# A change to a kernel

A Trainium2 kernel in raw Bass. Each change is traced through the code before it is run; then its result is given, and at the end why.

## The inputs

From the reference program:

~~~python
kernel_name = 'mk_metaformer_d1_conv_nchw768_r4_ed4381'
~~~

The reference program's inputs, by name, type and shape:

~~~text
x: float32 [8, 192, 16, 16]
L0_conv_Wq: float32 [192, 192]
L0_conv_Wk: float32 [192, 192]
L0_conv_Wv: float32 [192, 192]
L0_conv_Wo_w: float32 [192, 192]
L0_conv_Wo_b: float32 [192]
L0_conv_rel_pos_bias: float32 [12, 225]
L0_conv_rel_coords: int32 [64, 64]
L0_ffn_gate_w: float32 [192, 6]
L0_ffn_gate_b: float32 [6]
L0_ffn_w1: float32 [6, 192, 768]
L0_ffn_b1: float32 [6, 768]
L0_ffn_w2: float32 [6, 768, 192]
L0_ffn_b2: float32 [6, 192]
~~~

## The kernel

This version passes the check below. Parts that the changes do not touch are left out, as marked.

~~~python
import concourse.bass as bass
from concourse import mybir
from contextlib import ExitStack
import numpy as np
B, C, IMG = 8, 192, 16
WIN = 8
L = WIN * WIN
NH, HD = 12, 16
P = 128
N = B * IMG * IMG
NT = N // P
CH = C // 2
PAIRS = CH // (2 * HD)
E, F = 6, 768
FT = F // P
NREL = (2 * WIN - 1) ** 2
CAP = N + P
PADROW = E * CAP
NBLK = (2 * N + E * (P - 1)) // P
ROW = C + 2
SKIP = 1 << 20
EP = 8
PART = 3
PLACE = (0, 2, 1)
REST = C - P
NCH = 2 * E
EARLY = [("rest", 0), ("down", 0), ("rest", 1), ("down", 1), ("rest", 2), ("down", 2), ("rest", 3), ("down", 3),
# ... lines 28 to 30 left out
NPART = 2 * E + NCH
HW_F = F // 2
APART = (3, 5, 7, 9, 11, 13)
RC = 512
NSTEP = L * L // RC
MS = RC // L
GM = 14
NGRP = -(-L // GM)
# ... lines 39 to 45 stand in the diff
                  ("relrow", 2)):
    _at[_name] = (_n, _n + _w)
    _n += _w
NCONST = _n
def constants():
# ... lines 51 to 55 left out
    put("ident", np.eye(P))
    put("before", p[:, None] < p[None, :])
    put("parity", (p[:, None] // HD) % 2 == np.arange(2)[None, :])
# ... lines 59 to 127 stand in the diff
        gw_m = [xg[:, 0, CH:CG], xg[:, 1, 0:EP]]
        wo_c = [[pT[0:CH, 2 * n + k, 0:CH + k] for k in range(2)] for n in range(2)]
        crdi = qT[0:L, 0, 0:L].bitcast(i32)
        crdf = qT[0:L, 0, L:2 * L]
        crdc = qT[0:L, 1, 0:L // 2].bitcast(bf16)
# ... lines 133 to 136 left out
        padrow = row[1][1]
        rowin = [row[n][0] for n in range(2)]
# ... lines 139 to 143 left out
        seen = sb("seen", [P, E], bf16)
        slot_p = sb("slot_p", [P, 2, E])
# ... lines 146 to 169 stand in the diff
            a, b = (up_ps[:, 0, :], up_ps[:, 1, :]) if t.last() else (bank7, bank[3])
            return a[:, 0:3 * P], b[:, 0:3 * P]
        def gathered(m):
            g = m // GM
            at = up_ps[:, g, :] if g < 4 else bank[2][:, :]
# ... lines 175 to 177 left out
        def bank_y(par):
            return bank[1 + 2 * par]
# ... lines 180 to 185 left out
        ident = cst[:, slice(*_at["ident"])]
        before = cst[:, slice(*_at["before"])]
# ... lines 188 to 192 left out
        s_crd, s_gwl, s_wol, s_ones, s_eye = (sem(n) for n in ("s_crd", "s_gwl", "s_wol", "s_ones", "s_eye"))
        p_mean, v_gwm, p_woc, v_woc, p_wom, v_wom = (sem(n) for n in ("p_mean", "v_gwm", "p_woc", "v_woc", "p_wom", "v_wom"))
        s_xin = [sem("s_xin0"), sem("s_xin1")]
        s_raw1 = [sem("s_raw10"), sem("s_raw11")]
        s_raw2 = [sem("s_raw20"), sem("s_raw21")]
        s_set, s_rel, s_apart = sem("s_set"), sem("s_rel"), sem("s_apart")
        s_parts, s_rows = sem("s_parts"), sem("s_rows")
        s_cast, p_crd, p_bc, s_hot, p_gat, s_bias = (sem(n) for n in ("s_cast", "p_crd", "p_bc", "s_hot", "p_gat", "s_bias"))
        s_hi, s_lo = sem("s_hi"), sem("s_lo")
# ... lines 202 to 211 left out
        s_scat = [sem("s_scat0"), sem("s_scat1")]
        p_tot, v_tab, v_gate, a_gate, s_pad = (sem(n) for n in ("p_tot", "v_tab", "v_gate", "a_gate", "s_pad"))
        s_rowin = [sem("s_rowin0"), sem("s_rowin1")]
        p_bx, p_up, p_hT, p_dn = (sem(n) for n in ("p_bx", "p_up", "p_hT", "p_dn"))
        a_hi, a_gelu, a_ylow = (sem(n) for n in ("a_hi", "a_gelu", "a_ylow"))
# ... lines 217 to 222 stand in the diff
        s_out = sem("s_out")
        FIRST, LAST = -2, NT + 2
# ... lines 225 to 233 left out
            def after(self, k):
                return not self.fixed or self.n >= k
# ... lines 236 to 246 stand in the diff
        block = ctx.enter_context(nc.Block())
        @block.sync
        def _(sp):
            def load_x(t):
                if not t.there():
                    return
                if t.after(2):
                    sp.wait_ge(p_x, t.n - 1)
# ... lines 255 to 264 stand in the diff
                kind, m = EARLY[n]
                if m >= 2:
                    sp.wait_ge(s_lo, EARLY.index((kind, m - 2)) + 1)
                if kind == "rest":
# ... lines 269 to 290 left out
                load_early(n)
            load_x(Tile(0, 3))
# ... lines 293 to 299 stand in the diff
                    if isinstance(i, int) and i == 0:
                        sp.wait_ge(s_lo, EARLY.index(("down", 2)) + 1)
                    else:
                        sp.wait_ge(s_lo, NEARLY + 2 * i - 1)
                    load_down(DOWN0 + i, 0)
                if r == 1 and (not isinstance(i, int) or i < E):
                    if isinstance(i, int) and i == 0:
                        sp.wait_ge(s_lo, EARLY.index(("rest", 4)) + 1)
                    else:
                        sp.wait_ge(s_lo, NEARLY + 2 * i)
                    load_first(i)
            for s in range(0, 3):
# ... lines 312 to 318 stand in the diff
            with sp.Fori(LOOP_A, E - 1) as i:
                slot_(i, 0)
# ... lines 321 to 326 left out
            def load_rows(b, par):
                if not isinstance(b, int) or b >= 2:
                    sp.wait_ge(v_ring, b - 1)
                at = sp.value_load(off_i[0:1, bass.ds(b, 1)], min_val=0, max_val=PADROW)
                if isinstance(b, int) and b == 0:
# ... lines 332 to 346 stand in the diff
                sp.dma_start(back[:, 2 * b:2 * b + 2, :], made_v[b]).then_inc(s_back[b], 16)
            for b in range(B):
                sp.wait_ge(a_z, b + 1)
                sp.dma_start(out_v[b], oc[b]).then_inc(s_out, 16)
            sp.wait_ge(s_out, 16 * B)
        @block.gpsimd
        def _(pool):
            def rstd_of(t, ready, mv_, veps_, rstd_, g_v, g_r, eps):
                if not t.there():
                    return
                wait_apart(pool, ready, t.n + 1)
                pool.tensor_scalar(veps_[:, :], mv_[:, 1:2], eps, None, ALU.add).then_inc(g_v, 1)
# ... lines 359 to 369 stand in the diff
                                   w2s[:, bass.ds(c * (FT // 2), FT // 2), 0:C].bitcast(f32), ALU.subtract).then_inc(s_lo, 1)
            def early_lo(n):
                pool.wait_ge(s_hi, n + 1)
                kind, m = EARLY[n]
                if kind == "rest":
# ... lines 375 to 417 left out
            for s in range(NT, LAST + 1):
                slot_(s // 2, s % 2)
# ... lines 420 to 440 stand in the diff
            for k, a in enumerate((0, NREL - P)):
                act.dma_start(relraw[:, k, :], relT[a:a + P, :]).then_inc(s_const, 16)
# ... lines 443 to 491 left out
            def slot_(i, r):
# ... lines 493 to 512 left out
                    second_row(old)
                if now.fixed and now.n == 0:
# ... lines 515 to 522 stand in the diff
            def down_hi(c, par):
                act.activation(w2s[:, bass.ds(c * (FT // 2), FT // 2), 0:C], raw2[par][:, :, :], ACT.Copy).then_inc(s_hi, 1)
            def early_hi(n):
# ... lines 526 to 532 stand in the diff
            for n in range(2):
# ... lines 534 to 549 left out
            def gelu(b):
# ... lines 551 to 582 stand in the diff
            act.wait_ge(v_gate, 3)
            second_apart(APART[0])
            for b in range(B):
                if b + 1 < len(APART):
# ... lines 587 to 591 left out
        def _(dve):
            dve.memset(ones_f, 1.0)
            dve.memset(gw[:, :, E:EP], 0.0).then_inc(s_ones, 1)
            dve.memset(ones[:, :], 1.0)
# ... lines 596 to 602 stand in the diff
                    dve.memset(row[n][k][:, C:ROW], 0.0)
            dve.memset(gb[:, E:EP], NEG).then_inc(s_set, 1)
# ... lines 605 to 619 left out
            def rel_part(k):
                of = relrest[k - 2] if k >= 2 else relraw
# ... lines 622 to 628 left out
            for k in range(2):
                ins = dve.scalar_tensor_tensor(out=gw_m[k], in0=up_ps[0:CH, 3, 0:EP], scalar=-1.0 / C, in1=gw[:, k, :],
# ... lines 631 to 639 left out
            def bias_of(g):
                a, b = g * GM, min(L, (g + 1) * GM)
                at = up_ps[:, g, :] if g < 4 else bank[2][:, :]
# ... lines 643 to 815 left out
            def then(ins):
                step[0] += 1
                ins.then_inc(v_tab, 1)
                dve.wait_ge(v_tab, step[0])
            dve.wait_ge(s_table, 16)
            dve.wait_ge(p_tot, 1)
            dve.tensor_tensor(upto_f[:, :], bank[0][0:1, 0:E], region[0:1, :], ALU.subtract)
# ... lines 823 to 845 stand in the diff
            dve.wait_ge(v_gate, 1)
            dve.reciprocal(gates[:, 0, :], gtmp[:, :]).then_inc(v_gate, 1)
            dve.wait_ge(v_gate, 2)
            dve.tensor_tensor(gates[:, 1, :], gates[:, 1, :], gates[:, 0, :], ALU.mult).then_inc(v_gate, 1)
            dve.memset(xe[REST:REST + 2, :].bitcast(f32), 1.0)
            def x_parts(b, par):
                dve.wait_ge(p_bx, b + 1)
# ... lines 853 to 870 stand in the diff
                    dve.wait_ge(s_made[par], 16 * turn)
# ... lines 872 to 894 stand in the diff
                        dve.wait_ge(s_back[t // 2], 16)
# ... lines 896 to 911 left out
        def _(pe):
            def mm(o, a, b_, start=True, stop=True):
                return pe.matmul(o, a, b_, start=start, stop=stop)
# ... lines 915 to 958 left out
            def exponentials(t):
# ... lines 960 to 970 left out
                for x_ in range(NH // 2):
                    o = banks_pT(t)[x_ // 3][:, (x_ % 3) * P:(x_ % 3 + 1) * P]
                    at = 4 * (x_ % PAIRS) + 2 * (x_ // PAIRS)
# ... lines 974 to 985 left out
            def project(t, pieces=range(4)):
# ... lines 987 to 990 left out
                for piece in pieces:
                    w_sb, half = (wq, wk)[piece // 2], piece % 2
# ... lines 993 to 1098 left out
            for m in range(2):
                for k in range(2):
                    at = (2 * m + k) * P
# ... lines 1102 to 1119 left out
            def expert(b):
                return pe.value_load(exp_i[0:1, bass.ds(b, 1)], min_val=0, max_val=E - 1)
            def rows_in(b, par, done):
                pe.wait_ge(s_rowin[par], done)
                if not isinstance(b, int) or b >= 1:
                    pe.wait_ge(v_bx, b)
# ... lines 1126 to 1141 stand in the diff
                    pe.wait_ge(v_lo, 2 * b)
                for f in range(FT):
                    ins = pe.transpose(up_ps[:, 2 + f // 3, (f % 3) * P:(f % 3 + 1) * P], hid[:, f * P:(f + 1) * P], ident)
                ins.then_inc(p_hT, 1)
            def down(b, par, e):
                if not isinstance(b, int) or b >= 2:
                    pe.wait_ge(v_yrow, b - 1)
                at2 = e * (FT * 2 * C)
                w2f = w2s[:, :, :].rearrange("p a c -> p (a c)")
# ... lines 1151 to 1158 stand in the diff
            pe.wait_ge(s_lo, NPART)
            pe.wait_ge(s_rows, 16 * 2)
            e_now = expert(0)
# ... lines 1162 to 1181 stand in the diff
                parts = [z[t % 4]]
                if t not in APART:
                    pe.wait_ge(v_z, t + 1 - sum(u < t for u in APART))
# ... lines 1185 to 1195 left out
def kernel(x, L0_conv_Wq, L0_conv_Wk, L0_conv_Wv, L0_conv_Wo_w, L0_conv_Wo_b, L0_conv_rel_pos_bias,
# ... lines 1197 to 1199 left out
    c, table, places = constants()
# ... lines 1201 to 1213 left out
~~~

## The check

Each version is built for the chip and then run in the instruction-level simulator with its race detector on. The run must end, and the outputs must be finite and agree with the reference within bounds. A version can fail by a data race, a semaphore race, a deadlock, NaN or inf, wrong values, a read of memory that it has not written, or a refusal by the build. The simulator fills memory that was never written with NaN and refuses most reads of bytes that still belong to an earlier tile.

## Change 1, to the kernel above

~~~diff
--- before.py
+++ after.py
@@ -39,7 +39,13 @@
 NLOAD = 6
 CG = C // 2 + EP
 CW = C + EP
-TABLE = 11
+TABLE = 18
+SING, PAIR = 7, 15
+NUNIT = SING + PAIR
+PIECE = 3
+PW = F // PIECE
+WIDE = 2 * P
+STAGES = 10464
 _at = {}
 _n = 0
 for _name, _w in (("ident", P), ("before", P), ("parity", 2), ("experts", 2 * E), ("region", E),
@@ -59,69 +65,85 @@
     put("experts", np.tile(np.arange(E), 2)[None, :])
     put("region", (np.arange(E) * CAP)[None, :])
     put("relrow", np.stack([p, np.where(p >= 2 * P - NREL, p + NREL - P, -1)], 1))
-    table = np.concatenate([np.repeat(np.arange(NBLK), E), (np.arange(E)[None, :] <= np.arange(E)[:, None]).reshape(-1),
-                            np.arange(NBLK) * P]).astype(np.float32)[None, :]
+    unit = np.concatenate([np.arange(SING), np.arange(PAIR)])
+    table = np.concatenate([np.repeat(unit, E), (np.arange(E)[None, :] <= np.arange(E)[:, None]).reshape(-1),
+                            unit * np.repeat([P, WIDE], [SING, PAIR])]).astype(np.float32)[None, :]
     place = 2 * (p[:, None, None] + P * np.arange(NT)[None, :, None]) + np.arange(2)[None, None, :]
     places = np.concatenate([place.reshape(P, 2 * NT), np.full((P, 1), SKIP)], 1).astype(np.int32)
     return c, table, places
-def program(nc, x, wqT, wkT, wvT, woT, wo_b, relT, coords, gate_w, gate_b, w1, b1, w2, b2,
+def program(nc, x, wqT, wkT, wvT, woT, wo_b, relT, coords, gate_w, gate_b, w1_in, b1, w2_in, b2,
             const_d, table_d, place_d, out):
     f32, f32r, i32, u32 = mybir.dt.float32, mybir.dt.float32r, mybir.dt.int32, mybir.dt.uint32
     bf16 = mybir.dt.bfloat16
     ALU, ACT, AX = mybir.AluOpType, mybir.ActivationFunctionType, mybir.AxisListType
     NEG = -3.0e38
-    routed = nc.dram_tensor("routed", [PADROW + P, ROW], f32, kind="Internal").ap()
+    routed = nc.dram_tensor("routed", [PADROW + WIDE, ROW], f32, kind="Internal").ap()
     made = nc.dram_tensor("made", [2 * N, C], f32, kind="Internal").ap()
     with ExitStack() as ctx:
-        def sb(name, shape, dt=f32):
-            return ctx.enter_context(nc.sbuf_tensor(name, shape, dt))
+        def sb(name, shape, dt=f32, stage=ctx):
+            return stage.enter_context(nc.sbuf_tensor(name, shape, dt))
         def sem(name):
             return ctx.enter_context(nc.semaphore(name))
         cst = sb("cst", [P, NCONST])
         places = sb("places", [P, 2 * NT + 1], i32)
-        wq, wk, wv = (sb(n, [CH, 2, C]) for n in ("wq", "wk", "wv"))
-        wo = sb("wo", [CH + 1, 2, 2 * CG])
-        gw = sb("gw", [CH, 2, EP])
-        xg = sb("xg", [CH, 2, CG])
         gb, lg = sb("gb", [P, EP]), sb("lg", [P, EP])
-        w1h, w1m, w1l = (sb(n, [P, E, F], f32r) for n in ("w1h", "w1m", "w1l"))
-        w1e = sb("w1e", [REST + 2, E, F], f32r)
+        w1 = sb("w1all", [P, E, PIECE, 4, PW], f32r)
+        w1h, w1l, w1m = (w1[:, :, :, n, :] for n in range(3))
+        w1e = w1[0:REST + 2, :, :, 3, :]
         w2s = sb("w2s", [P, E * FT, 2 * C], f32r)
         b2all = sb("b2all", [P, E * C])
-        raw1 = [sb(f"raw1_{n}", [P, F]) for n in range(2)]
-        raw2 = [sb(f"raw2_{n}", [P, FT // 2, C]) for n in range(2)]
-        bias = sb("bias", [P, 2, NH, L], bf16)
-        eye = sb("eye", [P, P], bf16)
         ones = sb("ones", [P, P], bf16)
-        earlier = sb("earlier", [P, P], bf16)
         arena = sb("arena", [P, 4 * RC])
-        c_block = arena[0:1, 3 * RC:3 * RC + NBLK * E].rearrange("p (a b) -> p a b", a=NBLK)
-        c_upto = arena[0:1, 3 * RC + NBLK * E:3 * RC + NBLK * E + E * E].rearrange("p (a b) -> p a b", a=E)
-        c_row = arena[0:1, 3 * RC + (NBLK + E) * E:3 * RC + (NBLK + E) * E + NBLK]
-        c_all = arena[0:1, 3 * RC:3 * RC + (NBLK + E) * E + NBLK]
-        split = sb("split", [P, 4 * RC], f32r)
-        hTh = split[:, 0:F].rearrange("p (f t) -> p f t", f=FT)
-        hTl = split[:, F:2 * F].rearrange("p (f t) -> p f t", f=FT)
+        c_block = arena[0:1, 3 * RC:3 * RC + NUNIT * E].rearrange("p (a b) -> p a b", a=NUNIT)
+        c_upto = arena[0:1, 3 * RC + NUNIT * E:3 * RC + NUNIT * E + E * E].rearrange("p (a b) -> p a b", a=E)
+        c_row = arena[0:1, 3 * RC + (NUNIT + E) * E:3 * RC + (NUNIT + E) * E + NUNIT]
+        c_all = arena[0:1, 3 * RC:3 * RC + (NUNIT + E) * E + NUNIT]
         ytok = sb("ytok", [P, NT, 2 * CG])
-        b1raw = b2all[0:E, 0:F]
-        b1parts = [w1l[0:E, E - 1 - k, :] for k in range(2)]
-        xin = [sb("xin", [CH, 2, P]), arena[0:CH, RC:RC + 2 * P].rearrange("p (k n) -> p k n", k=2)]
-        xpad = sb("xpad", [P, ROW])
+        with ExitStack() as attention:
+            def early(name, shape, dt=f32):
+                return sb(name, shape, dt, attention)
+            wq, wk, wv = (early(n, [CH, 2, C]) for n in ("wq", "wk", "wv"))
+            wo = early("wo", [CH + 1, 2, 2 * CG])
+            gw = early("gw", [CH, 2, EP])
+            xg = early("xg", [CH, 2, CG])
+            raw1 = [early(f"raw1_{n}", [P, F]) for n in range(2)]
+            raw2 = [early(f"raw2_{n}", [P, FT // 2, C]) for n in range(2)]
+            bias = early("bias", [P, 2, NH, L], bf16)
+            eye = early("eye", [P, P], bf16)
+            earlier = early("earlier", [P, P], bf16)
+            xin0 = early("xin", [CH, 2, P])
+            xpad = early("xpad", [P, ROW])
+            xnT = early("xnT", [CH, 2, P])
+            qT = early("qT", [CH, 2, P])
+            kbd = early("kbd", [CH, 2, 2, 2, L])
+            vbd = [early(f"vbd{n}", [P, 2, NH // 2, 2, HD + 1]) for n in range(2)]
+            soft = early("soft", [P, 3 * NH * L])
+            oT = early("oT", [CH + 1, 2, P])
+            osb = early("osb", [P, C])
+        with ExitStack() as experts_stage:
+            def late(name, shape, dt=f32):
+                return sb(name, shape, dt, experts_stage)
+            fix = late("fix", [P, PIECE, 4, PW], f32r)
+            xh, xl, xm, xe = (late(n, [P, WIDE], f32r) for n in ("xh", "xl", "xm", "xe"))
+            hTh, hTl = (late(n, [P, FT, WIDE], f32r) for n in ("hTh", "hTl"))
+            wide = late("wide", [P, FT, WIDE])
+            ylow = [late(f"ylow{n}", [P, C]) for n in range(2)]
+        with ExitStack() as end:
+            z = [sb(f"z{n}", [P, C], f32, end)[:, :] for n in range(4)]
+            apart = [sb(f"apart{n}", [P, C], f32, end)[:, :] for n in range(len(APART))]
+            oc_more = [sb(f"oc{n}", [CH, 2, 2 * P], f32, end) for n in range(4)]
+        sb("stages", [P, STAGES])
+        hid = wide[:, 0:3, :].rearrange("p a b -> p (a b)")
+        b1raw = b2all[0:E, 0:F].rearrange("e (q c) -> e q c", q=PIECE)
+        b1parts = [w1l[0:E, E - 1 - k, :, :] for k in range(2)]
+        xin = [xin0, arena[0:CH, RC:RC + 2 * P].rearrange("p (k n) -> p k n", k=2)]
         xn = xpad[:, 0:C]
-        xnT = sb("xnT", [CH, 2, P])
-        qT = sb("qT", [CH, 2, P])
-        kbd = sb("kbd", [CH, 2, 2, 2, L])
-        vbd = [sb(f"vbd{n}", [P, 2, NH // 2, 2, HD + 1]) for n in range(2)]
-        soft = sb("soft", [P, 3 * NH * L])
         prob = [soft[:, n * NH * L:(n + 1) * NH * L].rearrange("p (h m) -> p h m", h=NH) for n in range(2)]
         pT = soft[:, 2 * NH * L:3 * NH * L].rearrange("p (a b) -> p a b", a=NH // 2)
         hot = [ytok[:, 4:NT, :].rearrange("p a c -> p (a c)").bitcast(bf16)[:, 0:L * L].rearrange("p (m l) -> p m l", m=L),
                soft[:, :].bitcast(bf16)[:, 0:L * L].rearrange("p (m l) -> p m l", m=L)]
-        hid = pT[:, :, :].rearrange("p a b -> p (a b)")
-        oT = sb("oT", [CH + 1, 2, P])
         rmax = sb("rmax", [P, NH])
         inv = sb("inv", [P, NH])
-        osb = sb("osb", [P, C])
         relraw, *relrest = (osb[:, n * 2 * NH:(n + 1) * 2 * NH].rearrange("p (k h) -> p k h", k=2) for n in range(3))
         rel3 = osb[:, 6 * NH:9 * NH].bitcast(bf16).rearrange("p (k h t) -> p k h t", k=2, t=3)
         ones_f = xnT[0:CH, 0, 0:CH]
@@ -146,24 +168,23 @@
         slot = [sb(f"slot{n}", [P, 2], i32) for n in range(2)]
         gates = sb("gates", [P, 2, NT])
         gtmp = sb("gtmp", [P, NT])
-        tot_i, nb_i = (sb(n, [1, E], i32) for n in ("tot_i", "nb_i"))
-        tot_f, nb_f, last_f, upto_f, hop = (sb(n, [1, E]) for n in ("tot_f", "nb_f", "last_f", "upto_f", "hop"))
-        lead = sb("lead", [1, E + 1])
-        tri = arena[0:1, 0:E * E].rearrange("p (a b) -> p a b", a=E)
-        past, past_n = (arena[0:1, n * RC:n * RC + NBLK * E].rearrange("p (a b) -> p a b", a=NBLK) for n in (1, 2))
-        exp_f, base_f, off_f = (sb(n, [1, NBLK]) for n in ("exp_f", "base_f", "off_f"))
-        exp_i, off_i = (sb(n, [1, NBLK], i32) for n in ("exp_i", "off_i"))
-        xh, xl, xm, xe = (split[:, 2 * F + n * P:2 * F + (n + 1) * P] for n in range(4))
-        ylow = [prob[n][:, 6:9, :].rearrange("p a b -> p (a b)") for n in range(2)]
+        tot_i, nb_i, two_i = (sb(n, [1, E], i32) for n in ("tot_i", "nb_i", "two_i"))
+        tot_f, nb_f, two_f, upto_f, room, swap = (sb(n, [1, E]) for n in ("tot_f", "nb_f", "two_f", "upto_f", "room", "swap"))
+        upto_two = sb("upto_two", [1, E])
+        count_of, last_of, hop_of = ([sb(f"{n}{k}", [1, E]) for k in range(2)] for n in ("count_of", "last_of", "hop_of"))
+        lead_of = [sb(f"lead_of{k}", [1, E + 1]) for k in range(2)]
+        tri = [arena[0:1, k * E * E:(k + 1) * E * E].rearrange("p (a b) -> p a b", a=E) for k in range(3)]
+        past, past_n = (arena[0:1, n * RC:n * RC + NUNIT * E].rearrange("p (a b) -> p a b", a=NUNIT) for n in (1, 2))
+        exp_f, base_f, off_f = (sb(n, [1, NUNIT]) for n in ("exp_f", "base_f", "off_f"))
+        exp_i, off_i = (sb(n, [1, NUNIT], i32) for n in ("exp_i", "off_i"))
         ring = sb("ring", [P, NBLK], i32)
         dest = [sb(f"dest{n}", [P, 1], i32) for n in range(2)]
-        free = [arena[:, n * 4 * P:(n + 1) * 4 * P] for n in range(4)] + [bias[:, :, :, :].bitcast(f32).rearrange("p t a b -> p (t a b)"), hid, raw1[0], raw1[1]]
-        oc = [part[0:CH, 0:4 * P].rearrange("p (k n) -> p k n", k=2) for part in free]
+        free = [arena[:, n * 4 * P:(n + 1) * 4 * P] for n in range(4)]
+        oc = [part[0:CH, 0:4 * P].rearrange("p (k n) -> p k n", k=2) for part in free] + [part[:, :, :] for part in oc_more]
         back = w2s[:, 0:NT, :].bitcast(f32)
-        apart = [raw2[n % 2].rearrange("p f c -> p (f c)")[:, n // 2 * C:(n // 2 + 1) * C] for n in range(6)]
-        z = [prob[n % 2][:, n // 2 * 3:n // 2 * 3 + 3, :].rearrange("p a b -> p (a b)") for n in range(4)]
         bank = [ctx.enter_context(nc.psum_tensor(f"bank{n}", [P, 512], f32)) for n in range(4)]
         up_ps = ctx.enter_context(nc.psum_tensor("up_ps", [P, 4, 512], f32))
+        up_flat = up_ps[:, 0:2, :].rearrange("p n c -> p (n c)")[:, 0:F]
         s_ps = up_ps[:, 0:3, 0:2 * P]
         bank7 = up_ps[:, 3, :]
         def banks_pT(t):
@@ -217,6 +238,8 @@
         v_lo, v_bxh, v_bx, v_ring, v_yrow = (sem(n) for n in ("v_lo", "v_bxh", "v_bx", "v_ring", "v_yrow"))
         s_b2, g_b2 = sem("s_b2"), sem("g_b2")
         s_made = [sem("s_made0"), sem("s_made1")]
+        s_fix = [sem(f"s_fix{n}") for n in range(PIECE)]
+        p_wup, a_wgelu, a_whi, v_wlo, p_wdn = (sem(n) for n in ("p_wup", "a_wgelu", "a_whi", "v_wlo", "p_wdn"))
         s_back = [sem(f"s_back{n}") for n in range(B)]
         s_table = sem("s_table")
         v_z1, v_z, p_z, a_z, a_apart, v_lone = (sem(n) for n in ("v_z1", "v_z", "p_z", "a_z", "a_apart", "v_lone"))
@@ -236,11 +259,15 @@
         def wait_apart(eng, semaphore, value):
             eng.wait_ge(semaphore, value)
             eng.sem_inc(s_apart, 1)
+        def pieces(ap):
+            return ap.rearrange("p (q c) -> p q c", q=PIECE)
+        def piece_of(part, e):
+            return part[:, bass.ds(e, 1), :, :].rearrange("p a q c -> p (a q) c")
         def windows(ap):
             return ap.rearrange("p (i w j) -> p w i j", i=WIN, w=2)
         def windowed(ap):
             return ap.rearrange("p (w i j) -> p w i j", w=2, i=WIN)
-        w2_v = w2.rearrange("e (k f p) n -> (e k) p f n", k=2, p=P)
+        w2_v = w2_in.rearrange("e (k f p) n -> (e k) p f n", k=2, p=P)
         x_v = x.rearrange("b (k p) h w -> b p k (h w)", p=CH)
         out_v = out.rearrange("b (k p) h w -> b p k (h w)", p=CH)
         made_v = made.rearrange("(b t p k) c -> b p t (k c)", b=B, p=P, k=2)
@@ -255,10 +282,10 @@
                 sp.dma_start(xin[t.par][:, :, :], x_v[bass.ds(t.pair, 1), :, :, t.par * P:(t.par + 1) * P]
                              .rearrange("b p k n -> (b p) k n")).then_inc(s_xin[t.par], 16)
             def load_first(e):
-                sp.dma_start(raw1[0][:, :], w1[bass.ds(e, 1), 0:P, :].rearrange("a p f -> (a p) f")).then_inc(s_raw1[0], 16)
+                sp.dma_start(raw1[0][:, :], w1_in[bass.ds(e, 1), 0:P, :].rearrange("a p f -> (a p) f")).then_inc(s_raw1[0], 16)
             def load_rest(e):
                 for n in range(2):
-                    sp.dma_start(raw1[e % 2][n * REST:(n + 1) * REST, :], w1[e, P:C, :]).then_inc(s_raw1[e % 2], 16)
+                    sp.dma_start(raw1[e % 2][n * REST:(n + 1) * REST, :], w1_in[e, P:C, :]).then_inc(s_raw1[e % 2], 16)
             def load_down(c, par):
                 sp.dma_start(raw2[par][:, :, :], w2_v[bass.ds(c, 1), :, :, :].rearrange("a p f n -> (a p) f n")).then_inc(s_raw2[par], 16)
             def load_early(n):
@@ -293,7 +320,8 @@
             sp.wait_ge(g_dst, 3)
             sp.dma_start(routed[0:PADROW, :].rearrange("(e r) c -> r e c", e=E)[0:P, :, :],
                          padrow[:, :].unsqueeze(1).to_broadcast([P, E, ROW])).then_inc(s_pad, 16)
-            sp.dma_start(routed[PADROW:PADROW + P, :], padrow[:, :]).then_inc(s_pad, 16)
+            sp.dma_start(routed[PADROW:PADROW + WIDE, :].rearrange("(e r) c -> r e c", e=2),
+                         padrow[:, :].unsqueeze(1).to_broadcast([P, 2, ROW])).then_inc(s_pad, 16)
             def slot_(i, r):
                 load_x(Tile(i, r + 4))
                 if r == 0 and (not isinstance(i, int) or DOWN0 + i < NCH):
@@ -312,7 +340,7 @@
                 slot_(s // 2, s % 2)
             sp.wait_ge(s_parts, 2)
             for k in range(2):
-                sp.dma_start(w1e[REST + k:REST + k + 1, :, :].bitcast(f32),
+                sp.dma_start(w1e[REST + k:REST + k + 1, :, :, :].bitcast(f32),
                              b1parts[k].bitcast(f32)).then_inc(s_rows, 16)
             for s in range(3, 2 * LOOP_A):
                 slot_(s // 2, s % 2)
@@ -332,15 +360,37 @@
                     for n in range(2):
                         sp.wait_ge(s_scat[n], 32 * (NT // 2))
                 sp.dma_start(rowin[par][:, :], routed[bass.ds(at, P), :]).then_inc(s_rowin[par], 16)
+            def load_weights(p):
+                e = sp.value_load(exp_i[0:1, bass.ds(p + SING, 1)], min_val=0, max_val=E - 1)
+                for q in range(PIECE):
+                    if not isinstance(p, int) or p >= 1:
+                        sp.wait_ge(p_wup, PIECE * p - (PIECE - 1 - q))
+                    sp.dma_start(fix[:, q, 0:3, :].rearrange("p s c -> p (s c)").bitcast(f32),
+                                 w1[:, bass.ds(e, 1), q, 0:3, :].rearrange("p a s c -> p (a s c)").bitcast(f32)).then_inc(s_fix[q], 16)
+                    sp.dma_start(fix[0:REST + 2, q, 3, :].bitcast(f32),
+                                 w1e[:, bass.ds(e, 1), q, :].rearrange("p a c -> p (a c)").bitcast(f32)).then_inc(s_fix[q], 16)
+            def load_pair(p):
+                sp.wait_ge(v_ring, SING + 2 * p)
+                at = sp.value_load(off_i[0:1, bass.ds(p + SING, 1)], min_val=0, max_val=PADROW)
+                for n in range(2):
+                    sp.dma_start(rowin[n][:, :], routed[bass.ds(at + n * P, P), :]).then_inc(s_rowin[n], 16)
             sp.wait_ge(s_pad, 16 * 2)
             sp.wait_ge(v_tab, TABLE)
             load_rows(0, 0)
             load_rows(1, 1)
-            with sp.Fori(1, NBLK // 2) as i:
-                load_rows(2 * i, 0)
-                load_rows(2 * i + 1, 1)
-            if NBLK % 2:
-                load_rows(NBLK - 1, 0)
+            sp.wait_ge(s_lo, NPART)
+            sp.wait_ge(s_rows, 16 * 2)
+            load_weights(0)
+            for b in range(2, SING):
+                load_rows(b, b % 2)
+            load_pair(0)
+            load_pair(1)
+            load_weights(1)
+            load_pair(2)
+            with sp.Fori(2, PAIR - 1) as p:
+                load_weights(p)
+                load_pair(p + 1)
+            load_weights(PAIR - 1)
             for n in range(2):
                 sp.wait_ge(s_made[n], 16 * ((NBLK + 1 - n) // 2))
             for b in range(B):
@@ -359,11 +409,10 @@
                 pool.wait_ge(g_v, t.n + 1)
                 pool.tensor_tensor(rstd_[:, :], veps_[:, :], half_neg[:, :], ALU.pow).then_inc(g_r, 1)
             def first_lo(e):
-                pool.tensor_tensor(w1l[:, bass.ds(e, 1), :].rearrange("p a f -> p (a f)"), raw1[0][:, :],
-                                   w1h[:, bass.ds(e, 1), :].rearrange("p a f -> p (a f)").bitcast(f32),
+                pool.tensor_tensor(piece_of(w1l, e), pieces(raw1[0][:, :]), piece_of(w1h, e).bitcast(f32),
                                    ALU.subtract).then_inc(s_lo, 1)
             def rest_lo(e):
-                pool.tensor_tensor(w1e[0:REST, e, :], raw1[e % 2][0:REST, :], w1m[0:REST, e, :].bitcast(f32),
+                pool.tensor_tensor(w1e[0:REST, e, :, :], pieces(raw1[e % 2][0:REST, :]), w1m[0:REST, e, :, :].bitcast(f32),
                                    ALU.subtract).then_inc(s_lo, 1)
             def down_lo(c, par):
                 pool.tensor_tensor(w2s[:, bass.ds(c * (FT // 2), FT // 2), C:2 * C], raw2[par][:, :, :],
@@ -420,21 +469,23 @@
             bound = pool.to_reg(2 * N - 1)
             pool.wait_ge(v_tab, TABLE)
             pool.wait_ge(s_b2, 16)
-            def add_b2(b, par):
-                e = pool.value_load(exp_i[0:1, bass.ds(b, 1)], min_val=0, max_val=E - 1)
-                pool.wait_ge(a_ylow, b + 1)
+            def add_b2(b, par, e):
+                wait_apart(pool, a_ylow, b + 1)
                 pool.tensor_tensor(ylow[par][:, :], ylow[par][:, :], b2all[:, bass.ds(e * C, C)], ALU.add).then_inc(g_b2, 1)
             def store_rows(b, par):
-                add_b2(b, par)
                 wait_apart(pool, v_yrow, b + 1)
                 pool.indirect_dma_start(
                     out=made[:, :], out_offset=bass.IndirectOffsetOnAxis(ap=dest[par][:, :], axis=0),
                     in_=yrow[par][:, 0:C], in_offset=None, bounds_check=bound, oob_is_err=False).then_inc(s_made[par], 16)
-            with pool.Fori(0, NBLK // 2) as i:
-                store_rows(2 * i, 0)
-                store_rows(2 * i + 1, 1)
-            if NBLK % 2:
-                store_rows(NBLK - 1, 0)
+            for b in range(SING):
+                add_b2(b, b % 2, pool.value_load(exp_i[0:1, b:b + 1], min_val=0, max_val=E - 1))
+                store_rows(b, b % 2)
+            with pool.Fori(0, PAIR) as p:
+                e_pair = pool.value_load(exp_i[0:1, bass.ds(p + SING, 1)], min_val=0, max_val=E - 1)
+                for n in range(2):
+                    add_b2(2 * p + SING + n, n, e_pair)
+                for n in range(2):
+                    store_rows(2 * p + SING + n, n)
         @block.scalar
         def _(act):
             act.dma_start(cst[:, :], const_d).then_inc(s_const, 16)
@@ -515,8 +566,7 @@
                     early_hi(9)
                 if r == 0 and (not isinstance(i, int) or 1 <= i <= E):
                     act.wait_ge(s_raw1[0], 16 * E + 16 * i)
-                    act.activation(w1h[:, bass.ds(i - 1, 1), :].rearrange("p a f -> p (a f)"), raw1[0][:, :],
-                                   ACT.Copy).then_inc(s_hi, 1)
+                    act.activation(piece_of(w1h, i - 1), pieces(raw1[0][:, :]), ACT.Copy).then_inc(s_hi, 1)
                 if r == 1 and (not isinstance(i, int) or 0 <= i and DOWN0 + i < NCH):
                     act.wait_ge(s_raw2[0], 16 * DOWN0 // 2 + 16 * (i + 1))
                     down_hi(DOWN0 + i, 0)
@@ -526,7 +576,7 @@
                 kind, m = EARLY[n]
                 if kind == "rest":
                     act.wait_ge(s_raw1[m % 2], 32 * (m // 2 + 1))
-                    act.activation(w1m[:, m, :], raw1[m % 2][:, :], ACT.Copy).then_inc(s_hi, 1)
+                    act.activation(w1m[:, m, :, :], pieces(raw1[m % 2][:, :]), ACT.Copy).then_inc(s_hi, 1)
                 else:
                     act.wait_ge(s_raw2[m % 2], 16 * (m // 2 + 1))
                     down_hi(m, m % 2)
@@ -551,32 +601,50 @@
                 act.wait_ge(p_up, b + 1)
                 if not isinstance(b, int) or b >= 1:
                     act.wait_ge(p_hT, b)
-                act.activation(hid.rearrange("p (n c) -> p n c", n=2), up_ps[:, 0:2, 0:HW_F], ACT.Gelu).then_inc(a_gelu, 1)
+                act.activation(hid, up_flat, ACT.Gelu).then_inc(a_gelu, 1)
             def hi(b):
                 act.wait_ge(p_hT, b + 1)
                 if not isinstance(b, int) or b >= 1:
                     act.wait_ge(p_dn, b)
                 for n in range(2):
-                    act.activation(hTh[:, 3 * n:3 * n + 3, :], up_ps[:, 2 + n, 0:3 * P].rearrange("p (a b) -> p a b", a=3),
+                    act.activation(hTh[:, 3 * n:3 * n + 3, 0:P], up_ps[:, 2 + n, 0:3 * P].rearrange("p (a b) -> p a b", a=3),
                                    ACT.Copy).then_inc(a_hi, 1)
             def ylow_(b, par):
                 act.wait_ge(p_dn, b + 1)
                 if not isinstance(b, int) or b >= 2:
                     act.wait_ge(v_yrow, b - 1)
                 act.activation(ylow[par][:, :], bank_y(par)[:, C:2 * C], ACT.Copy).then_inc(a_ylow, 1)
-            def blk(b, par):
+            def wide_gelu(p, q):
+                act.wait_ge(p_wup, PIECE * p + q + 1)
+                if not isinstance(p, int) or p >= 1:
+                    act.wait_ge(v_wlo, PIECE * p - (PIECE - 1 - q))
+                act.activation(wide[:, 2 * q:2 * q + 2, :], up_ps[:, q, :].rearrange("p (f t) -> p f t", f=2),
+                               ACT.Gelu).then_inc(a_wgelu, 1)
+            def wide_hi(p, q):
+                act.wait_ge(a_wgelu, PIECE * p + q + 1)
+                act.activation(hTh[:, 2 * q:2 * q + 2, :], wide[:, 2 * q:2 * q + 2, :], ACT.Copy).then_inc(a_whi, 1)
+            def wide_low(p):
+                act.wait_ge(p_wdn, p + 1)
+                for n in range(2):
+                    act.wait_ge(v_yrow, 2 * p + SING - 1 + n)
+                    act.activation(ylow[n][:, :], bank_y(n)[:, C:2 * C], ACT.Copy).then_inc(a_ylow, 1)
+            gelu(0)
+            for b in range(SING - 1):
                 hi(b)
-                if not isinstance(b, int) or b + 1 < NBLK:
-                    gelu(b + 1)
-                ylow_(b, par)
-            gelu(0)
-            blk(0, 0)
-            blk(1, 1)
-            with act.Fori(1, (NBLK - 1) // 2) as i:
-                blk(2 * i, 0)
-                blk(2 * i + 1, 1)
-            for b in range((NBLK - 1) // 2 * 2, NBLK):
-                blk(b, b % 2)
+                gelu(b + 1)
+                ylow_(b, b % 2)
+            hi(SING - 1)
+            for q in range(PIECE):
+                wide_gelu(0, q)
+            ylow_(SING - 1, (SING - 1) % 2)
+            for q in range(PIECE):
+                wide_hi(0, q)
+            with act.Fori(1, PAIR) as p:
+                wide_low(p - 1)
+                for q in range(PIECE):
+                    wide_gelu(p, q)
+                    wide_hi(p, q)
+            wide_low(PAIR - 1)
             def second_apart(t):
                 act.wait_ge(s_back[t // 2], 16)
                 act.activation(apart[APART.index(t)], back[:, t, C:2 * C], ACT.Copy, scale=gates[:, 1, t:t + 1]).then_inc(a_apart, 1)
@@ -596,7 +664,8 @@
             dve.memset(oT[CH:CH + 1, :, :], 1.0)
             dve.memset(half_neg[:, :], -0.5)
             dve.memset(bias[L:P, 1, :, :], 0.0)
-            dve.memset(lead[:, :], 0.0)
+            for k in range(2):
+                dve.memset(lead_of[k][:, :], 0.0)
             for n in range(2):
                 dve.memset(vbd[n][:, :, :, :, :], 0.0)
                 for k in range(2):
@@ -823,23 +892,50 @@
             then(dve.scalar_tensor_tensor(out=tot_f[:, :], in0=bank[0][0:1, 0:E], scalar=-1.0, in1=region[0:1, :],
                                           op0=ALU.add, op1=ALU.subtract))
             then(dve.tensor_copy(tot_i[:, :], tot_f[:, :]))
-            then(dve.tensor_scalar(nb_i[:, :], tot_i[:, :], 7, None, ALU.arith_shift_right))
-            then(dve.tensor_copy(nb_f[:, :], nb_i[:, :]))
-            nbb = nb_f[:, :].unsqueeze(1)
-            dve.tensor_tensor(tri[:, :, :], c_upto, nbb.to_broadcast([1, E, E]), ALU.mult)
-            dve.tensor_scalar(hop[:, :], nb_f[:, :], -float(P), float(CAP), ALU.mult, ALU.add)
-            then(dve.scalar_tensor_tensor(out=lead[:, 0:E], in0=nb_f[:, :], scalar=-float(P), in1=upto_f[:, :],
+            dve.tensor_scalar(nb_i[:, :], tot_i[:, :], 7, None, ALU.arith_shift_right)
+            then(dve.tensor_scalar(two_i[:, :], tot_i[:, :], 8, None, ALU.arith_shift_right))
+            dve.tensor_copy(nb_f[:, :], nb_i[:, :])
+            then(dve.tensor_copy(two_f[:, :], two_i[:, :]))
+            dve.scalar_tensor_tensor(out=lead_of[0][:, 0:E], in0=nb_f[:, :], scalar=-float(P), in1=upto_f[:, :],
+                                     op0=ALU.mult, op1=ALU.add)
+            then(dve.tensor_tensor(tri[2], c_upto, two_f[:, :].unsqueeze(1).to_broadcast([1, E, E]), ALU.mult))
+            then(dve.tensor_reduce(upto_two[:, :], tri[2], AX.X, ALU.add))
+            then(dve.tensor_tensor(room[:, :], two_f[:, :], upto_two[:, :], ALU.subtract))
+            then(dve.tensor_scalar(swap[:, :], room[:, :], upto_two[:, E - 1:E], -float(PAIR), ALU.add, ALU.add))
+            then(dve.scalar_tensor_tensor(out=room[:, :], in0=swap[:, :], scalar=0.0, in1=two_f[:, :], op0=ALU.max, op1=ALU.min))
+            then(dve.tensor_tensor(count_of[1][:, :], two_f[:, :], room[:, :], ALU.subtract))
+            then(dve.scalar_tensor_tensor(out=count_of[0][:, :], in0=count_of[1][:, :], scalar=-2.0, in1=nb_f[:, :],
                                           op0=ALU.mult, op1=ALU.add))
-            dve.tensor_reduce(last_f[:, :], tri[:, :, :], AX.X, ALU.add)
-            then(dve.tensor_tensor(hop[:, :], hop[:, :], lead[:, 0:E], ALU.subtract))
-            dve.tensor_tensor(past[:, :, :], c_block, last_f[:, :].unsqueeze(1).to_broadcast([1, NBLK, E]), ALU.is_ge)
-            then(dve.tensor_tensor(hop[:, :], hop[:, :], lead[:, 1:E + 1], ALU.add))
+            dve.scalar_tensor_tensor(out=lead_of[1][:, 0:E], in0=count_of[0][:, :], scalar=float(P), in1=lead_of[0][:, 0:E],
+                                     op0=ALU.mult, op1=ALU.add)
+            for k in range(2):
+                dve.tensor_tensor(tri[k], c_upto, count_of[k][:, :].unsqueeze(1).to_broadcast([1, E, E]), ALU.mult)
+            for k in range(2):
+                ins = dve.tensor_scalar(hop_of[k][:, :], count_of[k][:, :], -float((P, WIDE)[k]), float(CAP), ALU.mult, ALU.add)
+            then(ins)
+            for k in range(2):
+                dve.tensor_reduce(last_of[k][:, :], tri[k], AX.X, ALU.add)
+            for k in range(2):
+                ins = dve.tensor_tensor(hop_of[k][:, :], hop_of[k][:, :], lead_of[k][:, 0:E], ALU.subtract)
+            then(ins)
+            part = [slice(0, SING), slice(SING, NUNIT)]
+            for k, n in enumerate((SING, PAIR)):
+                dve.tensor_tensor(past[:, part[k], :], c_block[:, part[k], :],
+                                  last_of[k][:, :].unsqueeze(1).to_broadcast([1, n, E]), ALU.is_ge)
+            for k in range(2):
+                ins = dve.tensor_tensor(hop_of[k][:, :], hop_of[k][:, :], lead_of[k][:, 1:E + 1], ALU.add)
+            then(ins)
             dve.tensor_reduce(exp_f[:, :], past[:, :, :], AX.X, ALU.add)
-            then(dve.tensor_tensor(past_n[:, :, :], past[:, :, :], hop[:, :].unsqueeze(1).to_broadcast([1, NBLK, E]), ALU.mult))
+            for k, n in enumerate((SING, PAIR)):
+                ins = dve.tensor_tensor(past_n[:, part[k], :], past[:, part[k], :],
+                                        hop_of[k][:, :].unsqueeze(1).to_broadcast([1, n, E]), ALU.mult)
+            then(ins)
             dve.tensor_scalar(exp_i[:, :], exp_f[:, :], float(E - 1), None, ALU.min)
             then(dve.tensor_reduce(base_f[:, :], past_n[:, :, :], AX.X, ALU.add))
-            then(dve.scalar_tensor_tensor(out=off_f[:, :], in0=base_f[:, :], scalar=lead[:, 0:1], in1=c_row,
-                                          op0=ALU.add, op1=ALU.add))
+            for k in range(2):
+                ins = dve.scalar_tensor_tensor(out=off_f[:, part[k]], in0=base_f[:, part[k]], scalar=lead_of[k][:, 0:1],
+                                               in1=c_row[:, part[k]], op0=ALU.add, op1=ALU.add)
+            then(ins)
             then(dve.tensor_scalar(off_i[:, :], off_f[:, :], float(PADROW), None, ALU.min))
             dve.wait_ge(a_gate, 1)
             dve.tensor_scalar(gtmp[:, :], gates[:, 1, :], 1.0, None, ALU.add).then_inc(v_gate, 1)
@@ -853,18 +949,41 @@
                 if not isinstance(b, int) or b >= 1:
                     dve.wait_ge(p_up, b)
                 first, rest = bank[0][:, 0:P], bank[0][0:REST, P:2 * P]
-                dve.tensor_copy(xh, first)
+                dve.tensor_copy(xh[:, 0:P], first)
+                dve.tensor_copy(xe[0:REST, 0:P], rest)
+                dve.tensor_copy(xm[0:REST, 0:P], rest).then_inc(v_bxh, 1)
+                dve.tensor_copy(ring[:, bass.ds(b, 1)], rowin[par][:, C:C + 1].bitcast(i32)).then_inc(v_ring, 1)
+                dve.wait_ge(v_bxh, b + 1)
+                dve.tensor_tensor(xl[:, 0:P], first, xh[:, 0:P].bitcast(f32), ALU.subtract)
+                dve.tensor_tensor(xm[REST:P, 0:P], rest, xm[0:REST, 0:P].bitcast(f32), ALU.subtract).then_inc(v_bx, 1)
+            def wide_high(p):
+                dve.wait_ge(p_bx, p + SING + 1)
+                if isinstance(p, int) and p == 0:
+                    dve.wait_ge(p_up, SING)
+                else:
+                    dve.wait_ge(p_wup, PIECE * p)
+                first, rest = bank[0][:, 0:WIDE], bank[0][0:REST, WIDE:2 * WIDE]
+                dve.tensor_copy(xh[:, :], first)
                 dve.tensor_copy(xe[0:REST, :], rest)
                 dve.tensor_copy(xm[0:REST, :], rest).then_inc(v_bxh, 1)
-                dve.tensor_copy(ring[:, bass.ds(b, 1)], rowin[par][:, C:C + 1].bitcast(i32)).then_inc(v_ring, 1)
-                dve.wait_ge(v_bxh, b + 1)
-                dve.tensor_tensor(xl, first, xh.bitcast(f32), ALU.subtract)
+                for n in range(2):
+                    dve.tensor_copy(ring[:, bass.ds(2 * p + SING + n, 1)], rowin[n][:, C:C + 1].bitcast(i32)).then_inc(v_ring, 1)
+            def wide_rest(p):
+                first, rest = bank[0][:, 0:WIDE], bank[0][0:REST, WIDE:2 * WIDE]
+                dve.wait_ge(v_bxh, p + SING + 1)
+                dve.tensor_tensor(xl[:, :], first, xh[:, :].bitcast(f32), ALU.subtract)
                 dve.tensor_tensor(xm[REST:P, :], rest, xm[0:REST, :].bitcast(f32), ALU.subtract).then_inc(v_bx, 1)
+            def wide_lo(p, q):
+                dve.wait_ge(a_whi, PIECE * p + q + 1)
+                if not isinstance(p, int) or p >= 1:
+                    dve.wait_ge(p_wdn, p)
+                dve.tensor_tensor(hTl[:, 2 * q:2 * q + 2, :], wide[:, 2 * q:2 * q + 2, :],
+                                  hTh[:, 2 * q:2 * q + 2, :].bitcast(f32), ALU.subtract).then_inc(v_wlo, 1)
             def lo(b):
                 for n in range(2):
                     dve.wait_ge(a_hi, 2 * b + n + 1)
-                    dve.tensor_tensor(hTl[:, 3 * n:3 * n + 3, :], up_ps[:, 2 + n, 0:3 * P].rearrange("p (a b) -> p a b", a=3),
-                                      hTh[:, 3 * n:3 * n + 3, :].bitcast(f32), ALU.subtract).then_inc(v_lo, 1)
+                    dve.tensor_tensor(hTl[:, 3 * n:3 * n + 3, 0:P], up_ps[:, 2 + n, 0:3 * P].rearrange("p (a b) -> p a b", a=3),
+                                      hTh[:, 3 * n:3 * n + 3, 0:P].bitcast(f32), ALU.subtract).then_inc(v_lo, 1)
             def y_out(b, par, turn):
                 dve.wait_ge(g_b2, b + 1)
                 if not isinstance(b, int) or b >= 2:
@@ -872,23 +991,36 @@
                 dve.wait_ge(v_ring, b + 1)
                 dve.tensor_copy(dest[par][:, :], ring[:, bass.ds(b, 1)])
                 dve.tensor_tensor(yrow[par][:, 0:C], bank_y(par)[:, 0:C], ylow[par][:, :], ALU.add).then_inc(v_yrow, 1)
+            def wide_out(p):
+                for n in range(2):
+                    y_out(2 * p + SING + n, n, p + (SING + 1 - n) // 2)
             x_parts(0, 0)
             x_parts(1, 1)
-            def blk(b, par, turn):
+            for b in range(SING):
                 lo(b)
-                if not isinstance(b, int) or b + 2 < NBLK:
-                    x_parts(b + 2, par)
-                if not isinstance(b, int) or b >= 1:
-                    y_out(b - 1, 1 - par, turn)
-            blk(0, 0, 0)
-            blk(1, 1, 0)
-            blk(2, 0, 0)
-            with dve.Fori(1, (NBLK - 3) // 2) as i:
-                blk(2 * i + 1, 1, i)
-                blk(2 * i + 2, 0, i)
-            for b in range((NBLK - 3) // 2 * 2 + 1, NBLK):
-                blk(b, b % 2, (b - 1) // 2)
-            y_out(NBLK - 1, (NBLK - 1) % 2, (NBLK - 1) // 2)
+                if b + 2 < SING:
+                    x_parts(b + 2, b % 2)
+                else:
+                    wide_high(b + 2 - SING)
+                    wide_rest(b + 2 - SING)
+                if b >= 1:
+                    y_out(b - 1, 1 - b % 2, (b - 1) // 2)
+            y_out(SING - 1, (SING - 1) % 2, (SING - 1) // 2)
+            for q in range(PIECE):
+                wide_lo(0, q)
+            def wide_blk(p, more):
+                wide_out(p - 1)
+                for q in range(PIECE - 1):
+                    wide_lo(p, q)
+                if more:
+                    wide_high(p + 1)
+                wide_lo(p, PIECE - 1)
+                if more:
+                    wide_rest(p + 1)
+            with dve.Fori(1, PAIR - 1) as p:
+                wide_blk(p, True)
+            wide_blk(PAIR - 1, False)
+            wide_out(PAIR - 1)
             def gated(t, k):
                 if k == 0:
                     if t % 2 == 0:
@@ -1126,16 +1258,52 @@
                 pe.transpose(bank[0][:, 0:P], rowin[par][:, 0:P], ident)
                 ins = pe.transpose(bank[0][0:REST, P:2 * P], rowin[par][:, P:C], ident)
                 ins.then_inc(p_bx, 1)
+            products = [(xh, 0, P), (xl, 0, P), (xh, 1, P), (xm, 2, P), (xe, 3, REST + 2)]
             def up(b, e):
                 pe.wait_ge(v_bx, b + 1)
                 if not isinstance(b, int) or b >= 1:
                     pe.wait_ge(a_gelu, b)
-                products = [(xh, w1h, P), (xl, w1h, P), (xh, w1l, P), (xm, w1m, P), (xe, w1e, REST + 2)]
+                for q in range(PIECE):
+                    for k, (part, of, rows) in enumerate(products):
+                        w_e = w1[0:rows].rearrange("p a q s c -> p (a q s c)")[:, bass.ds((e * PIECE + q) * 4 * PW + of * PW, PW)]
+                        ins = mm(up_ps[:, q // 2, q % 2 * PW:(q % 2 + 1) * PW], part[0:rows, 0:P], w_e, start=k == 0,
+                                 stop=k == len(products) - 1)
+                ins.then_inc(p_up, 1)
+            def wide_up(p):
+                pe.wait_ge(v_bx, p + SING + 1)
+                for q in range(PIECE):
+                    pe.wait_ge(s_fix[q], 32 * p + 32)
+                    if not isinstance(p, int) or p >= 1:
+                        pe.wait_ge(a_wgelu, PIECE * p - (PIECE - 1 - q))
+                    elif q == 2:
+                        pe.wait_ge(v_lo, 2 * SING)
+                    for f in range(2):
+                        for k, (part, of, rows) in enumerate(products):
+                            ins = mm(up_ps[:, q, f * WIDE:(f + 1) * WIDE], fix[0:rows, q, of, f * P:(f + 1) * P],
+                                     part[0:rows, :], start=k == 0, stop=k == len(products) - 1)
+                    ins.then_inc(p_wup, 1)
+            def wide_rows(p):
                 for n in range(2):
-                    for k, (part, w_sb, rows) in enumerate(products):
-                        w_e = w_sb[0:rows, :, :].rearrange("p a f -> p (a f)")[:, bass.ds(e * F + n * HW_F, HW_F)]
-                        ins = mm(up_ps[:, n, 0:HW_F], part[0:rows, :], w_e, start=k == 0, stop=k == len(products) - 1)
-                ins.then_inc(p_up, 1)
+                    pe.wait_ge(s_rowin[n], 16 * p + 16 * ((SING + 1 - n) // 2 + 1))
+                pe.wait_ge(v_bx, p + SING)
+                for n in range(2):
+                    pe.transpose(bank[0][:, n * P:(n + 1) * P], rowin[n][:, 0:P], ident)
+                    ins = pe.transpose(bank[0][0:REST, WIDE + n * P:WIDE + (n + 1) * P], rowin[n][:, P:C], ident)
+                ins.then_inc(p_bx, 1)
+            def wide_down(p):
+                e = pe.value_load(exp_i[0:1, bass.ds(p + SING, 1)], min_val=0, max_val=E - 1)
+                w2f = w2s[:, :, :].rearrange("p a c -> p (a c)")
+                pe.wait_ge(v_yrow, 2 * p + SING)
+                for f in range(FT):
+                    if f % 2 == 0:
+                        pe.wait_ge(v_wlo, PIECE * p + f // 2 + 1)
+                    at = e * (FT * 2 * C) + f * 2 * C
+                    for n in range(2):
+                        mm(bank_y(n)[:, 0:2 * C], hTh[:, f, n * P:(n + 1) * P], w2f[:, bass.ds(at, 2 * C)], start=f == 0,
+                           stop=False)
+                        ins = mm(bank_y(n)[:, 0:C], hTl[:, f, n * P:(n + 1) * P], w2f[:, bass.ds(at, C)], start=False,
+                                 stop=f == FT - 1)
+                ins.then_inc(p_wdn, 1)
             def hidT(b):
                 pe.wait_ge(a_gelu, b + 1)
                 if not isinstance(b, int) or b >= 1:
@@ -1151,8 +1319,8 @@
                 for f in range(FT):
                     if f % 3 == 0:
                         pe.wait_ge(v_lo, 2 * b + f // 3 + 1)
-                    mm(bank_y(par)[:, 0:2 * C], hTh[:, f, :], w2f[:, bass.ds(at2 + f * 2 * C, 2 * C)], start=f == 0, stop=False)
-                    ins = mm(bank_y(par)[:, 0:C], hTl[:, f, :], w2f[:, bass.ds(at2 + f * 2 * C, C)], start=False,
+                    mm(bank_y(par)[:, 0:2 * C], hTh[:, f, 0:P], w2f[:, bass.ds(at2 + f * 2 * C, 2 * C)], start=f == 0, stop=False)
+                    ins = mm(bank_y(par)[:, 0:C], hTl[:, f, 0:P], w2f[:, bass.ds(at2 + f * 2 * C, C)], start=False,
                              stop=f == FT - 1)
                 ins.then_inc(p_dn, 1)
             pe.wait_ge(v_tab, TABLE)
@@ -1162,20 +1330,24 @@
             rows_in(0, 0, 16)
             up(0, e_now)
             rows_in(1, 1, 16)
-            def blk(b, par, nxt, done):
+            for b in range(SING):
                 hidT(b)
-                if nxt >= 1:
+                if b + 1 < SING:
                     up(b + 1, expert(b + 1))
-                if nxt >= 2:
-                    rows_in(b + 2, par, done)
-                down(b, par, expert(b))
-            blk(0, 0, 2, 32)
-            blk(1, 1, 2, 32)
-            with pe.Fori(1, (NBLK - 2) // 2) as i:
-                blk(2 * i, 0, 2, 16 * i + 32)
-                blk(2 * i + 1, 1, 2, 16 * i + 32)
-            for b in range((NBLK - 2) // 2 * 2, NBLK):
-                blk(b, b % 2, min(2, NBLK - 1 - b), 16 * (b // 2) + 32)
+                else:
+                    wide_up(0)
+                if b + 2 < SING:
+                    rows_in(b + 2, b % 2, 16 * (b // 2) + 32)
+                else:
+                    wide_rows(b + 2 - SING)
+                down(b, b % 2, expert(b))
+            with pe.Fori(0, PAIR - 2) as p:
+                wide_down(p)
+                wide_up(p + 1)
+                wide_rows(p + 2)
+            wide_down(PAIR - 2)
+            wide_up(PAIR - 1)
+            wide_down(PAIR - 1)
             for t in range(NT):
                 if t % 2 == 0 and t >= 4:
                     pe.wait_ge(a_z, t // 2 - 1)
~~~

### Trace

**Step 1. Hunks in order.**
- Constants: `TABLE = 18`, `SING, PAIR = 7, 15`, `PIECE = 3`, `WIDE = 256`, `STAGES = 10464`. The table is rebuilt for 22 units and `routed` grows.
- SBUF: `w1` becomes one tensor. Three stacked stages share bytes: attention, experts and end. `arena` views, `hid`, `xh..xe`, `hTh/hTl`, `ylow`, `z`, `apart` and `oc` move.
- `up_flat` and semaphores `s_fix`, `p_wup`, `a_wgelu`, `a_whi`, `v_wlo`, `p_wdn` are new.
- SP: pad rows, `load_weights`, `load_pair`. Pool: `add_b2` and `store_rows` order.
- ACT, DVE and PE: 7 single blocks, then 15 pairs with 256 tokens moving. DVE also gets a new routing table calculation.

**Step 2. Space.** Attention in floats: 1152+416+16+208+1536+1152+768+64+64+256+194+256+256+512+816+2304+256+192 = 10418, under 10464. Experts: 3072+1024+3072+1536+384 = 9088. End: 768+1152+2048 = 3968. The reservation covers all three. The old layout held 10418 plus `split` (2048) outside the reservation, so the total shrinks by about 2000 floats, less some small [1, E] tiles.

**Step 3. Table.** NBLK = 4858//128 = 37 = 7+2·15. The `then` calls are tot_f, tot_i, two_i, two_f, tri, upto_two, room, swap, room, count 1, count 0, hop, hop−lead, hop+lead, past_n, base_f, off_f, off_i: 18, matching `TABLE`. Every dependent pair has a `then` between; for instance `lead_of[1]` reads count 0 after call 11 and is read after call 12.

**Step 4. Can singles exceed 7?** `two` is floor(nb/2). The clamp removes max(0, total−15) pairs, counted from the first experts. If pairs are cut, singles = nb_total−30 ≤ 7; otherwise at most one odd block per expert, so 6. A unit past the end gives PADROW or more, clamped to PADROW. A pair then reads PADROW to PADROW+255, rows that the new pad DMA writes.

**Step 5. Weights.** In `up`, offset (e·3+q)·1024+of·256 matches layout [E,3,4,256]. The `products` order 0,0,1,2,3 matches h,h,l,m,e. Pieces q=0,1 fill bank 0 and q=2 the start of bank 1, so `up_flat[0:768]` is right. A second `start` in a bank clears bits and leaves finished data, as the Trainium skill's PSUM page states. `wide_up` writes hidden index 2q+f, as `wide_gelu` reads it.

**Step 6. Transition, PE.** At b=5: `hidT(5)`, `up(6)`, `wide_rows(0)`, `down(5)`. `wide_rows(0)` needs `s_rowin[0]` ≥ 80 (4 loads plus 1) and `s_rowin[1]` ≥ 64 (3 plus 1), and `v_bx` ≥ 7. At b=6: `hidT(6)`, `wide_up(0)`, `wide_rows(1)`, `down(6)`. `wide_up(0)` needs `v_bx` 8 from DVE b=5, and at q=2 `v_lo` 14, from `lo(6)`, which DVE issues before `wide_high(1)` waits for `p_wup` 3. No cycle. Banks 0 and 1 were read by `gelu(6)`, which `hidT(6)` waited for.

**Step 7. SP.** `load_pair(1)` waits for `v_ring` 9 and stands before `load_weights(1)`, so `wide_rows(1)` is fed. `load_weights(1)` waits 1, 2, 3 on `p_wup`, one per piece. `load_pair(2)` waits for 11, from `wide_high(1)`. Each `s_fix[q]` gains 32 per pair, matching 32p+32. At the middle, p=7 waits `p_wup` 19..21, then `v_ring` 23. The last `load_weights(14)` waits 40..42.

**Step 8. Pair loop.** DVE p=1: `wide_out(0)`, `wide_lo(1,0)`, `(1,1)`, `wide_high(2)`, `wide_lo(1,2)`, `wide_rest(2)`. `wide_high(2)` needs `p_bx` 10 from PE p=0, before `wide_down(1)` needs `v_wlo` 6. `wide_up(2)` needs `v_bx` 10. DVE's loop ends at p=13, preparing 14; PE prepares rows to 14 and runs `wide_down(14)` last. Counts agree.

**Step 9. Is `wide_low(0)` too early for `ylow[0]`?** Block 6 last read it, giving `v_yrow` 7, yet n=0 waits only for 6. Its other wait, `p_wdn` 1, follows `pe.wait_ge(v_yrow, 2 * p + SING)` = 7. The short count is covered. For p≥1, 2p+6+n is exact.

**Step 10. yrow and output.** Block 7 waits 16·4 on `s_made[0]` after blocks 0,2,4,6; block 8 waits 16·3 after 1,3,5. SP's final 16·19 and 16·18 equal 4+15 and 3+15. `hTh` is rewritten by `wide_hi(0)` after `ylow_(6)` waited for `p_dn` 7. `wide` over `hid` follows `p_hT` 7 in `hi(6)`. Pool does both `add_b2` before both stores, and neither needs the other's store.

**Step 11. Stage reuse into experts.** `fix` (0..3072) lies over `wq` to `raw1`. SP has waited for all scatters in `load_rows(0)`, then `s_lo` NPART. `xh`, `xl` and `xm` writes follow `p_bx`, behind PE's `s_lo` wait. `wide`, `hTh` and `hTl` follow later chains.

**Step 12. One write has no such guard.** `dve.memset(xe[REST:REST + 2, :]...)` covers floats 3840..4095; `raw2_0` is 3328..3903 and `raw2_1` 3904..4479. The last late chunk goes to `raw2[0]` at i=7, r=1 (slot 15), read by ACT then Pool. The memset stands after `dve.wait_ge(a_gate, 1)`, which by all signs ACT raises after its slots. Pool's `down_lo` of the last chunk is ordered only if a later Pool result feeds tile 15's routing, on which `p_tot` depends. Slots run to 18, and `rstd_of` is parameterised as if for two norms, so that is plausible. The deciding slot lines are left out.

**Step 13. Stage reuse into end.** `z`, `apart` and `oc_more` cover old `fix`, `xh`, `xl`, `xm` and part of `xe`. `second_apart` waits for `s_back`, which follows all `s_made`, hence all pair matmuls. The DVE path has its `s_back` wait in `gated`.

**Step 14. Legality.** `piece_of` merges a size-1 dimension. Transposes and matmuls stay within one bank: 256 moving columns up, 384 down. No DMA or Pool operand is in PSUM. The load of `b1` into the now 3-D `b1raw` is unprinted.

**Step 15. Weighing.** No printed line leads to a failure. The riskiest new access is the `xe` memset over `raw2`; `a_gate` closes ACT's side and the late-tile chain through `p_tot` probably closes Pool's. A race there would be the first failure. The forecast is a pass.

Verdict before the run: it passes the check (chance of passing: 75 in 100).

### Result

The version passed the check. It also gave the right result on a Trainium2 chip.

## Why change 1 passed

A near version failed with a data race:

~~~text
RaceCondition: Single-core race (core 0)
WRITE(wo) without proper synchronization with prior op WRITE(lead_of0) which is DVE instruction #7, but this WRITE is only synchronized with DVE instructions through #0. The current op is SDMA packets on HWDGE queue of SP (qSPDynamicHW) engines 0,1,2,3,4,5,6,7,8,9,10,11,12,13,14,15 (#3 on engine 0).
Prior Instruction I-1630 : DVE Memset out=[dt.float32@lead_of0_set:[[7, 1], [1, 7]]] mode=Const constant=0 
[cut]
~~~

From that version to this one:

~~~diff
--- before.py
+++ after.py
@@ -46,4 +46,5 @@
 PW = F // PIECE
 WIDE = 2 * P
+STAGES = 10464
 _at = {}
 _n = 0
@@ -132,4 +133,5 @@
             apart = [sb(f"apart{n}", [P, C], f32, end)[:, :] for n in range(len(APART))]
             oc_more = [sb(f"oc{n}", [CH, 2, 2 * P], f32, end) for n in range(4)]
+        sb("stages", [P, STAGES])
         hid = wide[:, 0:3, :].rearrange("p a b -> p (a b)")
         b1raw = b2all[0:E, 0:F].rearrange("e (q c) -> e q c", q=PIECE)
@@ -469,5 +471,5 @@
             pool.wait_ge(s_b2, 16)
             def add_b2(b, par, e):
-                pool.wait_ge(a_ylow, b + 1)
+                wait_apart(pool, a_ylow, b + 1)
                 pool.tensor_tensor(ylow[par][:, :], ylow[par][:, :], b2all[:, bass.ds(e * C, C)], ALU.add).then_inc(g_b2, 1)
             def store_rows(b, par):
~~~

The easiest break is the stacked layout. `attention`, `experts_stage` and `end` are ExitStacks that close while the kernel is still being described, so their bytes return to the allocator although `wo`, `fix` or `z` are used later. Every persistent `sb` after them could land on those bytes.

`sb("stages", [P, STAGES])` takes the freed range before `rmax`, `gates`, `lead_of` and the rest are allocated. Its 10464 floats per partition cover the largest stage, 10418, and the others, 9088 and 3968.

The near version lacks `STAGES = 10464` and this `sb` line. Its only other difference, `pool.wait_ge` for `wait_apart` in `add_b2`, touches neither tensor of the message. Its message names the pair: an SP-queue DMA write of `wo` against the DVE memset of `lead_of0`, shape [1, 7], which is `dve.memset(lead_of[k][:, :], 0.0)`. These names should never share bytes, and the DMA was ordered with DVE only through #0, while the memset is #7. The reservation removes the shared bytes, so no wait is needed. The rule comes from the code's scopes and the message.

Sharing between stages is intended and rests on waits: `load_weights(0)` follows the `s_scat` waits and `sp.wait_ge(s_lo, NPART)`, and `second_apart` waits for `s_back`.

The trace in hindsight. The forecast was right. Step 2 decided it: its sum 10418 against 10464 recounts exactly, as do 9088 and 3968. It says only that the reservation "covers all three"; it does not say that later persistent tiles such as `lead_of` would otherwise take the freed bytes, the fault the near version shows.

One detail of step 12 is false: SP loads `raw2[0]` under `if r == 0`, so the last load stands in slot 14, and only ACT's read of it stands at r=1, slot 15. Step 9's short count is real and closed by `pe.wait_ge(v_yrow, 2 * p + SING)`, which is 7 for pair 0.

Step 12 rested on left-out lines and a guess: slot 15, ACT's place for `a_gate`, and the Pool chain to `p_tot`. The pass shows the detector found no race in the `xe` memset over `raw2`; which line orders it is not printed. Step 14's unprinted `b1raw` load was accepted too.

To carry over. When SBUF tensors are allocated in scopes that close before the program uses them, check that a reservation at least as large as the biggest scope stands before any later allocation, then check the waits between the stages that share it.
